# A change to a kernel

A Trainium2 kernel in raw Bass. Each change is traced through the code before it is run; then its result is given, and at the end why.

## The inputs

From the reference program:

~~~python
kernel_name = 'mk_gnn_ffn_d2_gnn_r8_6d3f58'
~~~

The reference program's inputs, by name, type and shape:

~~~text
x: float32 [1250, 512]
src: int32 [41250]
dst: int32 [41250]
edge_attr_512: float32 [41250, 512]
L0_gnn_Wm: float32 [512, 512]
L0_gnn_bm: float32 [512]
L0_gnn_Wu: float32 [512, 1024]
L0_gnn_bu: float32 [512]
L0_gnn_gamma: float32 [512]
L0_gnn_beta: float32 [512]
L0_ffn_router_w: float32 [8, 512]
L0_ffn_w1_all: float32 [8, 256, 512]
L0_ffn_b1_all: float32 [8, 256]
L0_ffn_w2_all: float32 [8, 512, 256]
L0_ffn_b2_all: float32 [8, 512]
L1_gnn_eps: float32 []
L1_gnn_W1: float32 [512, 1024]
L1_gnn_b1: float32 [1024]
L1_gnn_g1: float32 [1024]
L1_gnn_be1: float32 [1024]
L1_gnn_W2: float32 [1024, 512]
L1_gnn_b2: float32 [512]
L1_gnn_g2: float32 [512]
L1_gnn_be2: float32 [512]
L1_ffn_gfc1_w: float32 [512, 512]
L1_ffn_gfc1_b: float32 [512]
L1_ffn_gfc2_w: float32 [8, 512]
L1_ffn_gfc2_b: float32 [8]
L1_ffn_W1: float32 [256, 512]
L1_ffn_b1: float32 [256]
L1_ffn_W2: float32 [512, 256]
L1_ffn_b2: float32 [512]
L1_ffn_ln_g: float32 [512]
L1_ffn_ln_b: float32 [512]
L1_ffn_tv_W1: float32 [8, 256, 512]
L1_ffn_tv_b1: float32 [8, 256]
L1_ffn_tv_W2: float32 [8, 512, 256]
L1_ffn_tv_b2: float32 [8, 512]
L1_ffn_tv_ln_g: float32 [8, 512]
L1_ffn_tv_ln_b: float32 [8, 512]
~~~

## The kernel

This version passes the check below. Parts that the changes do not touch are left out, as marked.

~~~python
from contextlib import ExitStack
import concourse.bass as bass
from concourse import mybir
F32 = mybir.dt.float32
F32R = mybir.dt.float32r
F16 = mybir.dt.float16
BF16 = mybir.dt.bfloat16
I32 = mybir.dt.int32
U32 = mybir.dt.uint32
ALU = mybir.AluOpType
ACT = mybir.ActivationFunctionType
AX = mybir.AxisListType.X
P = 128
NODES, D, EDGES = 1250, 512, 41250
TILES, TP = 10, 125
KT = D // P
GROUP = 4
SLOTS = 3
WIN = 20
BATCHES = -(-EDGES // (GROUP * P))
TABLE = BATCHES + 7
ROWS_IN = BATCHES + SLOTS
NPAD = 1280
SRC_PAD = 1250
QSTEP = 2000
# ... lines 26 to 32 stand in the diff
HID = 1024
EPS = 1e-5
MERGE = 0.03
COLS = [(0, 417), (417, 417), (834, 416)]
NC3 = len(COLS)
ADDED_LAST = 2
SPANS = [(0, 500), (500, 500), (1000, 250)]
F32R_SAFE = 2048
CONVERT = ("act", "dve", "act", "dve", "act", "dve", "act", "pool", "pool", "pool")
BANKS = 8
CHUNK = 384
SUB = CHUNK // P
EXPERT_ROWS = -(-NODES // CHUNK) * CHUNK
# ... lines 46 to 52 stand in the diff
                  ("be2", 4), ("gfc1_b", 4)]:
    VEC[_name] = (_at, _at + _n)
# ... lines 55 to 72 stand in the diff
    jobs += [("down", o, c) for o in range(KT) for c in range(NC3)]
# ... lines 74 to 79 left out
    jobs = []
# ... lines 81 to 95 left out
def gnn_ffn_kernel(nc, a, out, counts, slots):
    job_number = psum_jobs()
    norm_number = norm_calls()
    with ExitStack() as ctx:
        def sb(name, shape, dt=F32):
            return ctx.enter_context(nc.sbuf_tensor(name, shape, dt))
        def sem(name):
            return ctx.enter_context(nc.semaphore(name))
        XR = sb("X", [P, TILES * D])
        H = sb("H", [TP, TILES, D])
        HT = sb("HT", [P, KT, NODES])
        with nc.sbuf_tensor("AT", [P, TILES * NPAD], F32R) as AT:
            pass
# ... lines 109 to 115 stand in the diff
        ident = sb("ident", [P, P])
        vec = sb("vec", [P, NVEC])
        small = sb("small", [P, 208])
        rng = sb("rng", [2, TABLE + 8], I32)
        AT3 = AT[0:TP, :].rearrange("p (s n) -> p s n", s=TILES)
        ATX = late[0:TP, :].rearrange("p (s n) -> p s n", s=TILES)
        def view(region, at, parts, *shape):
            n = 1
            for s in shape:
                n *= s
            v = region[0:parts, at:at + n]
            if len(shape) == 2:
                return v.rearrange("p (a b) -> p a b", a=shape[0])
            return v
        X = view(XR, 0, TP, TILES, D)
        ZT = view(U, 0, P, KT, NPAD)
        UP = KT * NPAD
# ... lines 133 to 138 left out
        sums = [slot_view(XR, 4480, 128, s) for s in range(SLOTS)]
# ... lines 140 to 153 left out
        base_wide = view(U, UP + 2357, TABLE, P)
# ... lines 155 to 165 stand in the diff
        top_v = route(0, TILES, EXPERTS)
# ... lines 167 to 185 left out
        router_w = sb("router_w", [P, KT, EXPERTS])
# ... lines 187 to 199 stand in the diff
        back = [[view(U, t * D, TP, D), view(HTf, t * D, TP, D) if t < TILES - 1 else view(U, UP, TP, D)] for t in range(TILES)]
# ... lines 201 to 214 left out
        psum = [ctx.enter_context(nc.psum_tensor(f"psum{b}", [P, 512], F32)) for b in range(BANKS)]
        ln_st = sb("ln_st", [TP, TILES, 6])
        ln_mv = sb("ln_mv", [TP, TILES, 2])
        ln_rs = sb("ln_rs", [TP, TILES])
        ln_ve = sb("ln_ve", [TP, TILES])
        ln_nm = sb("ln_nm", [TP, TILES])
# ... lines 221 to 230 stand in the diff
        ch_ve = small[:, 37:38]
# ... lines 232 to 242 left out
        depth = small[0:1, 12:13]
# ... lines 244 to 246 left out
        ones = small[:, 80:208]
        def Q(t):
            return job_number[t]
        idx_in, x_in, vec_in, wmsg_in, wupd_in, rows_in = (sem(n) for n in (
# ... lines 251 to 253 left out
        tables = sem("tables")
# ... lines 255 to 261 stand in the diff
        hot_ready = [sem(f"hot_ready{s}") for s in range(SLOTS)]
        sums_full = [sem(f"sums_full{s}") for s in range(SLOTS)]
        sums_copied = [sem(f"sums_copied{s}") for s in range(SLOTS)]
# ... lines 265 to 285 left out
        counts_done, counts_safe, counts_stored, counts_restored = (sem(n) for n in (
# ... lines 287 to 294 stand in the diff
        over_ready = sem("over_ready")
        split_hi, split_lo, split_used = sem("split_hi"), sem("split_lo"), sem("split_used")
        h2_ready, h3_ready = sem("h2_ready"), sem("h3_ready")
# ... lines 298 to 328 left out
        def wait_converted(eng, s):
            eng.wait_ge(converted[CONVERT[s]], CONVERT[0:s + 1].count(CONVERT[s]))
# ... lines 331 to 365 left out
        def full(eng, job, loops=0):
            n = Q(job)
            eng.wait_ge(bank_full[n % BANKS], loops + (n // BANKS + 1))
        def emptied(eng, job):
            n = Q(job)
            eng.wait_ge(bank_free[n % BANKS], n // BANKS + 1)
        def spans_under(c, w, spans):
            return [q for q, (c0, w0) in enumerate(spans) if c0 < c + w and c < c0 + w0]
        def bank(job):
            return psum[Q(job) % BANKS]
        def frees(ins, job):
            ins.then_inc(bank_free[Q(job) % BANKS], 1)
        def tile(ap, t):
            return ap[:, :, t * TP:(t + 1) * TP]
# ... lines 380 to 386 left out
        def _(sp):
# ... lines 388 to 393 left out
            sp.dma_start(eps_in, a["eps"].broadcast_to([TP, 1])).then_inc(vec_in, 16)
            x_rows = a["x"].rearrange("(t p) d -> p t d", p=TP)
# ... lines 396 to 401 stand in the diff
                for s in range(SLOTS):
                    if not (isinstance(i, int) and i == 0 and s == 0):
                        sp.wait_ge(counts_full[s], i + 1)
                        load_rows(s, sp.snap(place.at() * (GROUP * P)))
# ... lines 406 to 421 stand in the diff
            over_reg = sp.alloc_register("over")
# ... lines 423 to 433 left out
                sp.wait_ge(counts_restored, 16)
# ... lines 435 to 441 stand in the diff
                sp.dma_start(moe_w2[s], a["moe_w2"][bass.ds(e, 1), :, :, :].rearrange("e p k f -> p (e k) f")).then_inc(moe_in[s], 16)
# ... lines 443 to 486 left out
            for t in range(TILES):
# ... lines 488 to 491 left out
                sp.dma_start(out[t * TP:t * TP + MAIN, :], X[0:MAIN, t, :]).then_inc(stored, 16)
                sp.dma_start(out[t * TP + MAIN:(t + 1) * TP, :], X[MAIN:TP, t, :]).then_inc(stored, 16)
# ... lines 494 to 499 stand in the diff
            pl.affine_select(out=ident[:, :], in_=ident[:, :], compare_op=ALU.not_equal, fill=1.0, base=0,
# ... lines 501 to 515 left out
            pl.affine_select(out=tri[:, :], in_=tri[:, :], compare_op=ALU.is_gt, fill=0.0, base=0,
# ... lines 517 to 525 stand in the diff
                pl.wait_ge(var_ready, norm_number[name, i] + 1)
                if name in ("up", "down"):
                    o, v = ch_rstd, ch_ve
                else:
                    o, v = ln_rs[:, i:i + 1], ln_ve[:, i:i + 1]
                pl.tensor_tensor(o, v, minus_half[0:v.shape[0], :], ALU.pow).then_inc(inv_std_ready, 1)
            def scale_and_shift(name, t):
                inv_std(name, t)
                pl.wait_ge(inv_std_ready, norm_number[name, t] + 1)
                pl.tensor_tensor(ln_nb[:, t:t + 1], ln_nm[:, t:t + 1], ln_rs[:, t:t + 1], ALU.mult).then_inc(shift_ready, 1)
# ... lines 536 to 538 left out
            for s in range(TILES):
# ... lines 540 to 545 stand in the diff
                                          H[:, t, :], None).then_inc(scattered, 16)
            waiting = []
            for t in range(TILES):
# ... lines 549 to 557 stand in the diff
                        waiting += ts
                if waiting:
                    scatter(waiting.pop(0))
# ... lines 561 to 571 stand in the diff
            for t in range(TILES):
# ... lines 573 to 588 left out
            emptied(pl, ("rows", 2))
# ... lines 590 to 597 stand in the diff
                if 1 <= t <= TILES - ADDED_LAST:
                    pl.wait_ge(y_ready, t)
                    pl.tensor_tensor(X[:, t - 1, :], X[:, t - 1, :], H[:, t - 1, :], ALU.add).then_inc(out_ready, 1)
# ... lines 601 to 608 stand in the diff
                ac.wait_ge(shift_ready, layer * TILES + t + 1)
                nc.scalar.activation(H[:, t, :], src, ACT.Identity, scale=ln_rs[:, t:t + 1],
                                     bias=ln_nb[:, t:t + 1]).then_inc(ready, 1)
# ... lines 612 to 615 left out
            def split_half(layer, k):
                r, s = divmod(k, TILES)
                at = half_slot(ac, layer, k)
                if layer * 2 * TILES + k >= 2 * GROUP:
                    ac.wait_ge(split_lo, layer * 2 * TILES + k - 2 * GROUP + 1)
                nc.scalar.activation(hi_half[0:TP, at, :], H[:, s, r * 256:(r + 1) * 256], ACT.Copy).then_inc(split_hi, 1)
            n_rounds = rounds(ac)
# ... lines 623 to 634 stand in the diff
                    copy_sums(s, i)
            ac.wait_ge(counts_safe, 1)
            for s in range(TILES):
                if CONVERT[s] == "act":
                    to, ex = in_place(s)
# ... lines 640 to 665 stand in the diff
            n_rounds = chunk_rounds(ac)
            for s in range(2):
                ac.sem_inc(hid_ready[s], 1)
            with ac.Fori(0, n_rounds) as i:
                for s in range(2):
                    for m in range(2):
                        ac.wait_ge(hid_full[s], i * 2 + (m + 1))
                        nc.scalar.activation(hidden[s][:, m, :], psum[4 + m][:, 0:CHUNK], ACT.Relu,
                                             bias=moe_w1[s][:, KT * FF + m:KT * FF + m + 1]).then_inc(hid_ready[s], 1)
# ... lines 675 to 681 stand in the diff
# ... lines 682 to 706 left out
            for job in h3_jobs():
# ... lines 708 to 714 stand in the diff
                if job[0] == "gate_hidden":
# ... lines 716 to 718 left out
                    nc.scalar.activation(bank(job)[:, 0:w], bank(job)[:, 0:w], ACT.Relu, bias=vec[:, g0 + o:g0 + o + 1],
# ... lines 720 to 726 stand in the diff
# ... lines 727 to 738 left out
        def _(ve):
# ... lines 740 to 742 left out
            def did(ins):
                steps[0] += 1
                ins.then_inc(dve, 1)
            def settle():
                ve.wait_ge(dve, steps[0])
            def chain(ins):
                did(ins)
                settle()
            def layer_norm_stats(src, t, negated=False):
                chain(nc.vector.bn_stats(ln_st[:, t, :], src))
                chain(nc.vector.bn_aggr(ln_mv[:, t, :], ln_st[:, t, :]))
                if negated:
                    nc.vector.tensor_scalar(ln_nm[:, t:t + 1], ln_mv[:, t, 0:1], -1.0, None, ALU.mult)
                nc.vector.tensor_scalar(ln_ve[:, t:t + 1], ln_mv[:, t, 1:2], EPS, None, ALU.add).then_inc(var_ready, 1)
            def normalize(dst, src, name, t):
                ve.wait_ge(inv_std_ready, norm_number[name, t] + 1)
                return nc.vector.tensor_scalar(dst, src, ln_mv[:, t, 0:1], ln_rs[:, t:t + 1], ALU.subtract, ALU.mult)
# ... lines 760 to 837 left out
            nc.vector.scalar_tensor_tensor(out=covers, in0=lows, scalar=high[0:BATCHES, :], in1=starts_after,
                                           op0=ALU.is_le, op1=ALU.mult).then_inc(cover_ready, 1)
# ... lines 840 to 862 stand in the diff
                    to, ex = in_place(s)
                    nc.vector.tensor_copy(to, ex).then_inc(converted["dve"], 1)
            def split_half(layer, k):
                r, s = divmod(k, TILES)
                at = half_slot(ve, layer, k)
# ... lines 868 to 872 left out
            for r in range(2):
                for q, (c, w) in enumerate(SPANS):
                    for f in range(2):
# ... lines 876 to 878 left out
                        frees(nc.vector.tensor_tensor(z, bank(job)[:, 0:w], z, ALU.add), job)
# ... lines 880 to 896 stand in the diff
                logits = bank(job)[0:TP, 0:len(ts) * EXPERTS].rearrange("p (t e) -> p t e", t=len(ts))
# ... lines 898 to 916 left out
            def place(g, ts):
# ... lines 918 to 932 left out
                for k in range(2):
                    ins = nc.vector.scalar_tensor_tensor(out=place_of[k][:, these], in0=top_f[:, these, k], scalar=float(EXPERT_ROWS),
# ... lines 935 to 939 left out
# ... lines 940 to 976 stand in the diff
                return v.unsqueeze(2).broadcast_to([TP, TILES, EXPERTS])
# ... lines 978 to 1072 left out
            for w, tv, ready in merges:
                if ready is w2m_ready:
                    ve.wait_ge(landed["tv_w2"], 16)
                for e in range(EXPERTS):
                    ins = nc.vector.scalar_tensor_tensor(out=w, in0=tv[e], scalar=gB[:, e:e + 1], in1=w,
# ... lines 1078 to 1088 left out
            for t in range(TILES):
# ... lines 1090 to 1093 left out
                    residual(t + 1)
# ... lines 1095 to 1101 stand in the diff
                nc.vector.tensor_tensor(X[:, t, :], X[:, t, :], H[:, t, :], ALU.add).then_inc(last_ready, 1)
        @block.tensor
        def _(pe):
# ... lines 1105 to 1107 left out
            def take(job, loops=0):
                n = Q(job)
                if n >= BANKS:
                    pe.wait_ge(bank_free[n % BANKS], loops + n // BANKS)
                return psum[n % BANKS]
            def fills(ins, job):
                ins.then_inc(bank_full[Q(job) % BANKS], 1)
            def product(job, out_ap, pairs, loops=0):
                take(job, loops)
                for i, (l, r) in enumerate(pairs):
                    mm = nc.tensor.matmul(out_ap, l, r, start=(i == 0), stop=(i == len(pairs) - 1))
                fills(mm, job)
# ... lines 1120 to 1122 left out
            nc.tensor.transpose(psum[1][0:TABLE, 0:P], b_max, ident[:, :]).then_inc(table_T, 1)
            pe.wait_ge(tables, 2)
# ... lines 1125 to 1130 stand in the diff
                pe.wait_ge(flushed[s], i + 1)
                for j in range(GROUP):
                    for f in range(KT):
                        mm = nc.tensor.matmul(psum[s][HOT * f:HOT * (f + 1), 0:P], dst_hot[s][:, j, :],
                                              edge_rows[s][:, j * D + f * P:j * D + (f + 1) * P], start=(j == 0),
                                              stop=(j == GROUP - 1), tile_position=(0, HOT * f))
                mm.then_inc(sums_full[s], 1)
                for j in range(GROUP):
# ... lines 1139 to 1158 stand in the diff
                                                 ident[0:TP, 0:TP])
                    mm.then_inc(h0_T, 1)
            with pe.Fori(SIDE, n_rounds) as i:
                for s in range(SLOTS):
# ... lines 1163 to 1193 stand in the diff
                                for q, (c, w) in enumerate(SPANS):
                                    job = (name, r, q, f)
                                    opens = s == 0 and part is hi_half
                                    b = take(job) if opens else bank(job)
# ... lines 1198 to 1208 stand in the diff
                        for f in range(2):
# ... lines 1210 to 1214 left out
            for r in range(2):
                counts_product("agg_in", 0, r)
                for q, (c, w) in enumerate(SPANS):
                    for f in range(2):
# ... lines 1219 to 1235 stand in the diff
                    mm = nc.tensor.transpose(b[:, f * TP:(f + 1) * TP], H[:, t, f * P:(f + 1) * P], ident[0:TP, 0:TP])
                fills(mm, job)
            def route(g, ts):
                job = ("router", g)
                take(job)
                for t in ts:
# ... lines 1242 to 1248 stand in the diff
                pe.wait_ge(picked, g + 1)
# ... lines 1250 to 1252 left out
                for j, t in enumerate(ts):
                    nc.tensor.matmul(b[0:TP, j * EXPERTS:(j + 1) * EXPERTS], tri[:, :], routed[:, t, :], start=False, stop=False,
                                     skip_group_check=True)
                    mm = nc.tensor.matmul(b[0:TP, (j + 1) * EXPERTS:(n + 1) * EXPERTS].rearrange("p (t e) -> p t e", e=EXPERTS),
                                          ones_b[:, :], routed[:, t:t + 1, :].broadcast_to([TP, n - j, EXPERTS]),
# ... lines 1258 to 1270 stand in the diff
                            pe.wait_ge(landed["router_w"], 16)
                        route(g, ts)
# ... lines 1273 to 1283 stand in the diff
            for g in range(len(GROUPS)):
# ... lines 1285 to 1470 left out
~~~

## The check

Each version is built for the chip and then run in the instruction-level simulator with its race detector on. The run must end, and the outputs must be finite and agree with the reference within bounds. A version can fail by a data race, a semaphore race, a deadlock, NaN or inf, wrong values, a read of memory that it has not written, or a refusal by the build. The simulator fills memory that was never written with NaN and refuses most reads of bytes that still belong to an earlier tile.

## Change 1, to the kernel above

~~~diff
--- before.py
+++ after.py
@@ -26,7 +26,7 @@
 STEPS = 64
 VISITS_MAX = (BATCHES * STEPS + 2) // SLOTS
 HOT = 32
-SIDE = 14
+SIDE = 26
 MAIN = 112
 TO_INT = 12582912.0
 EXPERTS, FF = 8, 256
@@ -46,7 +46,9 @@
 SLOT_ROWS = (EXPERTS + 1) * EXPERT_ROWS
 CHUNKS_MAX = EXPERTS + (2 * NODES - EXPERTS) // CHUNK
 W1_COLS = KT * FF + 2
-GROUPS = [(range(0, 3), 5, 6), (range(3, 6), 8, 9), (range(6, 8), 10, 11), (range(8, 10), 12, 12)]
+GROUPS = [(range(0, 3), 6, 7), (range(3, 6), 9, 10), (range(6, 8), 11, 12), (range(8, 10), 13, 13)]
+LAG = 3
+JOINT_AT, ROW_AT, OWN_AT, OWN = 3, 3 + KT * KT, 3 + KT * KT + KT, KT + 1
 VEC = {}
 _at = 0
 for _name, _n in [("bm", 4), ("b1", 8), ("g1", 8), ("be1", 8), ("b2", 4), ("g2", 4),
@@ -55,18 +57,16 @@
     _at += _n
 NVEC = _at
 def psum_jobs():
-    jobs = [("joint_w", k) for k in range(KT)] + [("joint_b",)]
-    jobs += [("deg", q) for q in range(3)]
-    jobs += [("agg_in", 0, c, f) for c in range(NC3) for f in range(2)]
-    jobs += [("deg_T",)]
+    jobs = [("agg_in", 0, c, f) for c in range(NC3) for f in range(2)]
+    jobs += [("deg",), ("deg_T",)]
     jobs += [("agg_in", 1, c, f) for c in range(NC3) for f in range(2)]
-    for t in range(TILES + 2):
+    for t in range(TILES + LAG):
         if t < TILES:
             jobs.append(("update", t))
         jobs += [("router", g) for g, (_, at, _) in enumerate(GROUPS) if at == t]
         jobs += [("rank", g) for g, (_, _, at) in enumerate(GROUPS) if at == t]
-        if t >= 2:
-            jobs.append(("h1_T", t - 2))
+        if t >= LAG:
+            jobs.append(("h1_T", t - LAG))
     jobs += [("router", len(GROUPS) - 1), ("rank", len(GROUPS) - 1)]
     jobs += [("gin", r, c, f) for r in range(2) for c in range(NC3) for f in range(2)]
     jobs += [("up", h, c) for h in range(8) for c in range(NC3)]
@@ -109,7 +109,7 @@
         late = sb("late", [P, TILES * NPAD])
         U = sb("U", [P, 8 * NODES])
         W = sb("W", [P, 8192])
-        rows = sb("rows", [TP, 3, D])
+        rows = sb("rows", [P, 3, D])
         with nc.sbuf_tensor("hi", [P, GROUP, D], F32R) as hi, nc.sbuf_tensor("lo", [P, GROUP, D], F32R) as lo:
             pass
         spare = sb("spare", [P, 2 * GROUP * D])
@@ -155,11 +155,9 @@
         above = view(U, UP + 2485, TABLE, STEPS)
         starts_after = view(U, 7680, BATCHES, BATCHES)
         covers = view(U, 7768, BATCHES, BATCHES)
-        joint_w = view(U, UP, P, KT, D)
-        joint_b = view(W, 0, TP, D)
+        joint_b = view(W, 6144, TP, D)
         bmB = view(W, 7424, P, KT, P)
-        degB = view(W, 6144, P, NODES)
-        recB = degB
+        deg_rows = view(W, 6656, 2 * HOT + 1, 4 * TP)
         def route(at, *shape):
             return view(W, 7396 + at, TP, *shape)
         moe_b2 = [view(W, 2048 + s * D, P, D) for s in range(2)]
@@ -187,13 +185,17 @@
         UT = view(U, 0, P, 8, NODES)
         eyeps = view(U, UP + 4700, TP, TP)
         w_msg = view(W, 0, P, KT, D)
+        joint = [w_msg[:, :, i * P:(i + 1) * P] for i in range(KT)]
         w_upd = view(W, 2048, P, 8, D)
-        upd = [view(U, UP + 2048 + s * D, TP, D) for s in range(2)]
-        act_out = [view(U, UP + 2048 + (2 + s) * D, TP, D) for s in range(2)]
-        moe_w1 = [U[:, UP:UP + W1_COLS], W[:, 4096:4096 + W1_COLS]]
+        upd = [view(U, UP + s * D, TP, D) for s in range(2)]
+        act_out = [view(U, UP + (2 + s) * D, TP, D) for s in range(2)]
+        moe_w1 = [U[:, UP + 2048:UP + 2048 + W1_COLS], W[:, 4096:4096 + W1_COLS]]
         moe_w2 = [view(W, s * 1024, P, 2, D) for s in range(2)]
         tok = [view(spare, s * SUB * D, P, SUB, D) for s in range(2)]
         HTf = HT[:, :, :].rearrange("p k n -> p (k n)")
+        h0T = [view(HTf, t * KT * TP, P, KT, TP) for t in range(TILES)]
+        own = [view(U, 7849 + t * D, TP, D) if t < 4 else view(HTf, (t - 4) * D, TP, D) for t in range(TILES)]
+        h1T = [view(HTf, 3072 + t % LAG * KT * TP, P, KT, TP) for t in range(TILES)]
         tokT = [view(HTf, s * KT * CHUNK, P, KT, CHUNK) for s in range(2)]
         hidden = [view(U, s * 2 * CHUNK, P, 2, CHUNK) for s in range(2)]
         moe_o = [view(U, 1536 + s * SUB * D, P, SUB, D) for s in range(2)]
@@ -221,10 +223,10 @@
         ln_nb = sb("ln_nb", [TP, TILES])
         bn_scale = sb("bn_scale", [P, 12])
         bn_shift = sb("bn_shift", [P, 12])
-        some = sb("some", [TP, TILES])
+        deg_inv = sb("deg_inv", [TP, TILES])
         rng_f = sb("rng_f", [2, TABLE])
         zeros = sb("zeros", [P, D], BF16)
-        ones_r = sb("ones_r", [P, P], F32R)
+        one_r = sb("one_r", [P, P], F32R)
         ch_stats = small[:, 16:34]
         ch_mv = small[:, 34:36]
         ch_rstd = small[:, 36:37]
@@ -255,7 +257,7 @@
         table_T = sem("table_T")
         rng_ready = sem("rng_ready")
         zeroed = sem("zeroed")
-        ones_r_set = sem("ones_r_set")
+        one_r_set = sem("one_r_set")
         h0_ready, h0_T, h0_copied = sem("h0_ready"), sem("h0_T"), sem("h0_copied")
         rows_landed = [sem(f"edge_rows_landed{s}") for s in range(SLOTS)]
         keys_ready = [sem(f"keys_ready{s}") for s in range(SLOTS)]
@@ -287,8 +289,9 @@
             "counts_done", "counts_safe", "counts_stored", "counts_restored"))
         converted = {n: sem(f"converted_by_{n}") for n in ("act", "dve", "pool")}
         var_ready, inv_std_ready = sem("var_ready"), sem("inv_std_ready")
-        mean_ready, bmB_ready = sem("mean_ready"), sem("bmB_ready")
-        gelu_in, gelu_done = sem("gelu_in"), sem("gelu_done")
+        bmB_ready = sem("bmB_ready")
+        gelu_done, beta_added = sem("gelu_done"), sem("beta_added")
+        side_full, side_copied = sem("side_full"), sem("side_copied")
         h1_ready, pair_b1_set = sem("h1_ready"), sem("pair_b1_set")
         logits_in, exp_done, carried = sem("logits_in"), sem("exp_done"), sem("carried")
         xh_done, bias_done = sem("xh_done"), sem("bias_done")
@@ -396,6 +399,9 @@
             def load_x(to):
                 sp.dma_start(to[0:MAIN, :, :], x_rows[0:MAIN, :, :]).then_inc(x_in, 16)
                 sp.dma_start(to[MAIN:TP, :, :], x_rows[MAIN:TP, :, :]).then_inc(x_in, 16)
+            load_x(H)
+            sp.dma_start(w_msg, a["w_msg"]).then_inc(wmsg_in, 16)
+            sp.dma_start(w_upd, a["w_upd"]).then_inc(wupd_in, 16)
             n_rounds = rounds(sp)
             place = Place(sp)
             def one_round(i):
@@ -406,16 +412,10 @@
                     place.advance()
             for i in range(SIDE):
                 one_round(i)
-                if i == 0:
-                    load_x(H)
-                if i == 4:
-                    sp.dma_start(w_msg, a["w_msg"]).then_inc(wmsg_in, 16)
-                if i == 5:
-                    sp.dma_start(w_upd, a["w_upd"]).then_inc(wupd_in, 16)
+                if i == 3:
+                    sp.dma_start(rows[:, :, :], a["rows"].unsqueeze(0).broadcast_to([P, 3, D])).then_inc(rows_in, 16)
                 if i == 6:
                     sp.dma_start(router_w[:, :, :], a["router_w"]).then_inc(landed["router_w"], 16)
-                if i in (7, 8, 9):
-                    sp.dma_start(rows[:, i - 7, :], a["rows"][i - 7:i - 6, :].broadcast_to([TP, D])).then_inc(rows_in, 16)
             with sp.Fori(SIDE, n_rounds) as i:
                 one_round(i)
             sp.wait_ge(over_ready, 1)
@@ -435,7 +435,7 @@
             load_x(X)
             sp.dma_start(slots.rearrange("(p r) (h d) -> p (r h) d", p=P, h=2), zeros[:, :].bitcast(F32).unsqueeze(1)
                          .broadcast_to([P, 2 * SLOT_ROWS // P, D // 2])).then_inc(cleared, 16)
-            sp.wait_ge(gelu_in, TILES)
+            emptied(sp, ("update", TILES - 1))
             def load_weights(s, e):
                 sp.dma_start(moe_w1[s], a["moe_w1"][bass.ds(e, 1), :, :].rearrange("e p n -> p (e n)")).then_inc(moe_in[s], 16)
                 sp.dma_start(moe_b2[s], a["moe_b2"][bass.ds(e, 1), :].broadcast_to([P, D])).then_inc(moe_in[s], 16)
@@ -494,6 +494,7 @@
             sp.wait_ge(stored, 32 * TILES)
         @block.gpsimd
         def _(pl):
+            pl.memset(U[:, 0:KT * NPAD], 0.0).then_inc(zeroed, 1)
             pl.memset(ident[:, :], 0.0).then_inc(pool, 1)
             pl.memset(minus_half, -0.5).then_inc(pool, 1)
             pl.wait_ge(pool, 2)
@@ -517,9 +518,6 @@
                              pattern=[[1, TP]], channel_multiplier=-1).then_inc(consts, 1)
             pl.iota(chunk_steps, pattern=[[CHUNK, 4]], base=0, channel_multiplier=0,
                     allow_small_or_imprecise_dtypes=True).then_inc(consts, 1)
-            pl.memset(U[:, 0:KT * NPAD], 0.0).then_inc(zeroed, 1)
-            for s in range(4):
-                pl.memset(ATX[:, s, :], 0.0).then_inc(zeroed, 1)
             pl.wait_ge(vec_in, 32)
             pl.tensor_scalar(eps1, eps_in, 1.0, None, ALU.add).then_inc(pool, 1)
             def inv_std(name, i):
@@ -540,6 +538,10 @@
                 if CONVERT[s] == "pool":
                     to, ex = in_place(s)
                     pl.tensor_copy(to, ex).then_inc(converted["pool"], 1)
+            pl.wait_ge(rows_in, 16)
+            pl.wait_ge(x_in, 64)
+            for t in range(TILES):
+                pl.tensor_tensor(X[:, t, :], X[:, t, :], rows[0:TP, 2, :], ALU.add).then_inc(beta_added, 1)
             def scatter(t):
                 for k in range(2):
                     pl.indirect_dma_start(slots[:, :], bass.IndirectOffsetOnAxis(ap=place_of[k][:, t:t + 1], axis=0),
@@ -549,9 +551,9 @@
                 inv_std("update", t)
                 if waiting:
                     scatter(waiting.pop(0))
-                inv_std("x1", t)
+                scale_and_shift("x1", t)
                 for g, (ts, _, at) in enumerate(GROUPS):
-                    if at == t + 1:
+                    if at == t + 2:
                         if g == 0:
                             pl.wait_ge(cleared, 16)
                         pl.wait_ge(placed, g + 1)
@@ -561,11 +563,11 @@
             for t in waiting:
                 scatter(t)
             for g, (ts, _, at) in enumerate(GROUPS):
-                if at > TILES:
+                if at > TILES + 1:
                     pl.wait_ge(placed, g + 1)
                     for t in ts:
                         scatter(t)
-            full(pl, ("update", TILES - 1))
+            emptied(pl, ("update", TILES - 1))
             pl.wait_ge(pool, 6)
             pl.tensor_scalar(eyeps, ident[0:TP, 0:TP], eps1, None, ALU.mult).then_inc(pool, 1)
             pl.wait_ge(moe_landed, 1)
@@ -590,8 +592,8 @@
             for t in range(TILES):
                 pl.wait_ge(h3_ready, t + 1)
                 emptied(pl, ("h3_T", t))
-                pl.tensor_tensor(H[:, t, :], H[:, t, :], rows[:, 0, :], ALU.add).then_inc(bias_done, 1)
-                pl.tensor_tensor(X[:, t, :], X[:, t, :], rows[:, 2, :], ALU.add).then_inc(bias_done, 1)
+                pl.tensor_tensor(H[:, t, :], H[:, t, :], rows[0:TP, 0, :], ALU.add).then_inc(bias_done, 1)
+                pl.tensor_tensor(X[:, t, :], X[:, t, :], rows[0:TP, 2, :], ALU.add).then_inc(bias_done, 1)
             for t in range(TILES + 1):
                 if t < TILES:
                     inv_std("y", t)
@@ -601,8 +603,9 @@
         @block.scalar
         def _(ac):
             ac.wait_ge(dve, 2)
-            nc.scalar.activation(ones_r[:, :], ones, ACT.Copy).then_inc(ones_r_set, 1)
-            for s in range(4, TILES):
+            for at, w, src in ((0, 64, zeros), (64, 1, ones), (65, 63, zeros)):
+                nc.scalar.activation(one_r[:, at:at + w], src[:, 0:1].broadcast_to([P, w]), ACT.Copy).then_inc(one_r_set, 1)
+            for s in range(TILES):
                 nc.scalar.activation(ATX[:, s, :], zeros[0:TP, 0:1].broadcast_to([TP, NPAD]), ACT.Copy).then_inc(zeroed, 1)
             ac.wait_ge(vec_in, 32)
             def normalized(layer, t, src, ready):
@@ -623,12 +626,25 @@
             for i in range(SIDE):
                 for s in range(SLOTS):
                     copy_sums(s, i)
-                if 2 <= i <= TILES + 1:
-                    normalized(0, i - 2, H[:, i - 2, :], h0_ready)
-                if i >= 4:
-                    t = i - 4
+                    v = i * SLOTS + s
+                    if JOINT_AT <= v < ROW_AT and (v - JOINT_AT) % KT == KT - 1:
+                        n = (v - JOINT_AT) // KT
+                        ac.wait_ge(side_full, n + 1)
+                        nc.scalar.activation(joint[n], psum[6][:, :].rearrange("p (k c) -> p k c", k=KT), ACT.Copy)\
+                          .then_inc(side_copied, 1)
+                    if v == OWN_AT - 1:
+                        ac.wait_ge(side_full, KT + 1)
+                        nc.scalar.activation(joint_b, psum[6][0:TP, :], ACT.Copy).then_inc(side_copied, 1)
+                    if OWN_AT <= v < OWN_AT + OWN * TILES and (v - OWN_AT) % OWN == OWN - 1:
+                        t = (v - OWN_AT) // OWN
+                        ac.wait_ge(side_full, KT + 2 + t)
+                        nc.scalar.activation(own[t], psum[6][0:TP, :], ACT.Copy).then_inc(side_copied, 1)
+                if 1 <= i <= TILES:
+                    normalized(0, i - 1, H[:, i - 1, :], h0_ready)
+                if 3 <= i <= TILES + 2:
+                    t = i - 3
                     ac.wait_ge(h0_T, t + 1)
-                    nc.scalar.activation(tile(HT, t), psum[7][:, 0:KT * TP].rearrange("p (k n) -> p k n", k=KT),
+                    nc.scalar.activation(h0T[t], psum[7][:, 0:KT * TP].rearrange("p (k n) -> p k n", k=KT),
                                          ACT.Copy).then_inc(h0_copied, 1)
             with ac.Fori(SIDE, n_rounds) as i:
                 for s in range(SLOTS):
@@ -640,26 +656,21 @@
                     nc.scalar.activation(to, ex, ACT.Copy).then_inc(converted["act"], 1)
             for k in range(2 * GROUP):
                 split_half(0, k)
-            for k in range(KT):
-                job = ("joint_w", k)
-                full(ac, job)
-                frees(nc.scalar.activation(joint_w[:, k, :], bank(job)[:, :], ACT.Copy), job)
-            full(ac, ("joint_b",))
-            frees(nc.scalar.activation(joint_b, bank(("joint_b",))[0:TP, :], ACT.Copy), ("joint_b",))
-            for q in range(3):
-                w = min(4, TILES - 4 * q) * TP
-                full(ac, ("deg", q))
-                frees(nc.scalar.activation(degB[:, q * 500:q * 500 + w], bank(("deg", q))[:, 0:w], ACT.Copy), ("deg", q))
             for k in range(2 * GROUP, 2 * TILES):
                 split_half(0, k)
-            for t in range(TILES + 2):
+                if k == TILES + 4:
+                    full(ac, ("deg",))
+                    frees(nc.scalar.activation(deg_rows, bank(("deg",))[0:2 * HOT + 1, 0:4 * TP], ACT.Copy), ("deg",))
+            for t in range(TILES + LAG):
                 if t < TILES:
-                    ac.wait_ge(gelu_in, t + 1)
+                    emptied(ac, ("update", t))
                     nc.scalar.activation(act_out[t % 2], upd[t % 2], ACT.Gelu).then_inc(gelu_done, 1)
-                if t >= 2:
-                    job = ("h1_T", t - 2)
+                if 2 <= t < TILES + 2:
+                    normalized(1, t - 2, X[:, t - 2, :], h1_ready)
+                if t >= LAG:
+                    job = ("h1_T", t - LAG)
                     full(ac, job)
-                    frees(nc.scalar.activation(tile(HT, t - 2), bank(job)[:, 0:KT * TP].rearrange("p (k n) -> p k n", k=KT),
+                    frees(nc.scalar.activation(h1T[t - LAG], bank(job)[:, 0:KT * TP].rearrange("p (k n) -> p k n", k=KT),
                                                ACT.Copy), job)
             ac.wait_ge(logits_in, 1)
             nc.scalar.activation(top_v, top_v, ACT.Exp).then_inc(exp_done, 1)
@@ -675,7 +686,7 @@
             for k in range(TILES + 5):
                 for t in (0, 1) if k == 0 else (k + 1,):
                     if t < TILES:
-                        normalized(1, t, X[:, t, :], h2_ready)
+                        normalized(2, t, X[:, t, :], h2_ready)
                 if k < TILES:
                     ac.wait_ge(h2_ready, k + 1)
                 split_half(1, k)
@@ -708,7 +719,7 @@
                 if job[0] == "h3_T":
                     for t in (0, 1) if job[1] == 0 else (job[1] + 1,):
                         if t < TILES:
-                            normalized(2, t, X[:, t, :], h3_ready)
+                            normalized(3, t, X[:, t, :], h3_ready)
                     full(ac, job)
                     frees(nc.scalar.activation(tile(HT, job[1]), bank(job)[:, 0:KT * TP].rearrange("p (k n) -> p k n", k=KT),
                                                ACT.Copy), job)
@@ -720,7 +731,7 @@
                                          accum_out=gsum[:, 3 * o + q:3 * o + q + 1]).then_inc(bank_free[Q(job) % BANKS], 1)
             for r in range(3):
                 full(ac, ("rows", r))
-                frees(nc.scalar.activation(rows[:, r, :], bank(("rows", r))[0:TP, :], ACT.Copy), ("rows", r))
+                frees(nc.scalar.activation(rows[0:TP, r, :], bank(("rows", r))[0:TP, :], ACT.Copy), ("rows", r))
             full(ac, ("b1m",))
             frees(nc.scalar.activation(b1m, bank(("b1m",))[:, 0:2], ACT.Copy), ("b1m",))
             emptied(ac, ("b1m",))
@@ -840,23 +851,23 @@
             ve.wait_ge(zeroed, TILES + 1)
             for i in range(SIDE):
                 one_round(i)
+                if i == 0:
+                    ve.wait_ge(x_in, 32)
+                    ve.wait_ge(vec_in, 32)
+                    bm = vec[:, VEC["bm"][0]:VEC["bm"][1]]
+                    nc.vector.tensor_copy(bmB, bm.unsqueeze(2).broadcast_to([P, KT, P])).then_inc(bmB_ready, 1)
                 if i == 1:
-                    ve.wait_ge(x_in, 32)
-                if i == 2:
                     ve.wait_ge(cover_full, 1)
-                    chain(nc.vector.tensor_reduce(depth, psum[6][0:1, 0:BATCHES], AX, ALU.max))
+                    chain(nc.vector.tensor_reduce(depth, psum[7][0:1, 0:BATCHES], AX, ALU.max))
                     chain(nc.vector.tensor_scalar(depth, depth, float(F32R_SAFE // (GROUP * P)), None, ALU.is_gt))
                     nc.vector.tensor_copy(over, depth).then_inc(over_ready, 1)
-                if 1 <= i <= TILES:
-                    layer_norm_stats(H[:, i - 1, :], i - 1, negated=True)
+                if i < TILES:
+                    layer_norm_stats(H[:, i, :], i, negated=True)
             with ve.Fori(SIDE, n_rounds) as i:
                 one_round(i)
             for s in range(SLOTS):
                 ve.wait_ge(flushed[s], n_rounds + 1)
             ve.sem_inc(counts_done, 1)
-            bm = vec[:, VEC["bm"][0]:VEC["bm"][1]]
-            ve.wait_ge(vec_in, 32)
-            nc.vector.tensor_copy(bmB, bm.unsqueeze(2).broadcast_to([P, KT, P])).then_inc(bmB_ready, 1)
             ve.wait_ge(counts_safe, 1)
             for s in range(TILES):
                 if CONVERT[s] == "dve":
@@ -880,17 +891,10 @@
                 if r == 0:
                     for k in range(TILES + 5, 2 * TILES):
                         split_half(0, k)
-                    full(ve, ("deg_T",))
-                    frees(nc.vector.tensor_scalar(some[:, :], bank(("deg_T",))[0:TP, 0:TILES], 0.0, None, ALU.is_gt), ("deg_T",))
-                    chain(nc.vector.tensor_scalar(recB, degB, 1.0, None, ALU.max))
-                    chain(nc.vector.reciprocal(recB, recB))
-            for q, (c, w) in enumerate(COLS):
-                for f in range(KT):
-                    for span in spans_under(c, w, SPANS):
-                        emptied(ve, ("agg_in", f // 2, span, f % 2))
-                    nc.vector.tensor_tensor(ZT[:, f, c:c + w], ZT[:, f, c:c + w], recB[:, c:c + w], ALU.mult)\
-                      .then_inc(mean_ready, 1)
-            emptied(ve, ("joint_b",))
+            full(ve, ("deg_T",))
+            chain(nc.vector.tensor_scalar(deg_inv[:, :], bank(("deg_T",))[0:TP, 0:TILES], 1.0, None, ALU.max))
+            frees(nc.vector.reciprocal(deg_inv[:, :], deg_inv[:, :]), ("deg_T",))
+            emptied(ve, ("deg_T",))
             def choose(g, ts):
                 job = ("router", g)
                 full(ve, job)
@@ -940,37 +944,34 @@
                 ve.wait_ge(carried, g + 1)
                 ve.sem_inc(bank_free[Q(job) % BANKS], 1)
             chain(nc.vector.memset(carry, 0.0))
-            ve.wait_ge(rows_in, 48)
-            ve.wait_ge(x_in, 64)
-            for t in range(TILES + 2):
+            ve.wait_ge(rows_in, 16)
+            for t in range(TILES + LAG):
                 g = act_out[(t - 1) % 2]
                 if 1 <= t <= TILES:
                     ve.wait_ge(gelu_done, t)
                     chain(nc.vector.tensor_tensor(g, g, H[:, t - 1, :], ALU.add))
                     layer_norm_stats(g, t - 1)
-                if t >= 2:
-                    normalize(H[:, t - 2, :], X[:, t - 2, :], "x1", t - 2).then_inc(h1_ready, 1)
+                    did(nc.vector.scalar_tensor_tensor(out=g, in0=g, scalar=ln_mv[:, t - 1, 0:1], in1=rows[0:TP, 1, :],
+                                                       op0=ALU.subtract, op1=ALU.mult))
                 if t < TILES:
                     job = ("update", t)
                     full(ve, job)
-                    frees(nc.vector.scalar_tensor_tensor(out=upd[t % 2], in0=joint_b, scalar=some[:, t:t + 1],
-                                                         in1=bank(job)[0:TP, :], op0=ALU.mult, op1=ALU.add), job)
-                    emptied(ve, job)
-                    nc.vector.tensor_tensor(upd[t % 2], upd[t % 2], rows[:, 0, :], ALU.add).then_inc(gelu_in, 1)
+                    frees(nc.vector.scalar_tensor_tensor(out=upd[t % 2], in0=bank(job)[0:TP, :], scalar=deg_inv[:, t:t + 1],
+                                                         in1=own[t], op0=ALU.mult, op1=ALU.add), job)
                 if 1 <= t <= TILES:
                     x = X[:, t - 1, :]
-                    chain(normalize(g, g, "update", t - 1))
-                    chain(nc.vector.tensor_tensor(g, g, rows[:, 1, :], ALU.mult))
-                    chain(nc.vector.tensor_tensor(g, g, rows[:, 2, :], ALU.add))
-                    chain(nc.vector.tensor_tensor(x, x, g, ALU.add))
-                    layer_norm_stats(x, t - 1)
+                    ve.wait_ge(inv_std_ready, norm_number["update", t - 1] + 1)
+                    ve.wait_ge(beta_added, t)
+                    settle()
+                    chain(nc.vector.scalar_tensor_tensor(out=x, in0=g, scalar=ln_rs[:, t - 1:t], in1=x, op0=ALU.mult, op1=ALU.add))
+                    layer_norm_stats(x, t - 1, negated=True)
                 for g, (ts, routed_at, placed_at) in enumerate(GROUPS):
                     if placed_at == t:
                         place(g, ts)
                     if routed_at == t:
                         choose(g, ts)
             for g, (ts, _, placed_at) in enumerate(GROUPS):
-                if placed_at > TILES + 1:
+                if placed_at > TILES + 2:
                     choose(g, ts)
                     place(g, ts)
             def per_node(v):
@@ -1095,7 +1096,7 @@
                 settle()
                 chain(nc.vector.bn_aggr(ln_mv[:, t, :], ln_st[:, t, :]))
                 nc.vector.tensor_scalar(ln_ve[:, t:t + 1], ln_mv[:, t, 1:2], EPS, None, ALU.add).then_inc(var_ready, 1)
-                nc.vector.scalar_tensor_tensor(out=h, in0=h, scalar=ln_mv[:, t, 0:1], in1=rows[:, 1, :],
+                nc.vector.scalar_tensor_tensor(out=h, in0=h, scalar=ln_mv[:, t, 0:1], in1=rows[0:TP, 1, :],
                                                op0=ALU.subtract, op1=ALU.mult).then_inc(y_scaled, 1)
             for t in range(TILES - ADDED_LAST, TILES):
                 ve.wait_ge(y_ready, t + 1)
@@ -1125,6 +1126,35 @@
             nc.tensor.matmul(psum[2][:, 0:TABLE], base_wide, ident[0:TABLE, 0:TABLE], start=True, stop=True).then_inc(table_T, 1)
             pe.wait_ge(tables, 3)
             nc.tensor.transpose(psum[3][0:2, 0:TABLE], stat, ident[0:TABLE, 0:TABLE]).then_inc(table_T, 1)
+            def beside(v):
+                if JOINT_AT <= v < ROW_AT:
+                    n, k = divmod(v - JOINT_AT, KT)
+                    if v == JOINT_AT:
+                        pe.wait_ge(wmsg_in, 16)
+                        pe.wait_ge(wupd_in, 16)
+                    left, right, ends = w_msg[:, k, n * P:(n + 1) * P], w_upd[:, KT + k, :], KT
+                elif ROW_AT <= v < OWN_AT:
+                    n, k = KT, v - ROW_AT
+                    if k == 0:
+                        pe.wait_ge(bmB_ready, 1)
+                    left, right, ends = bmB[:, k, 0:TP], w_upd[:, KT + k, :], KT
+                elif OWN_AT <= v < OWN_AT + OWN * TILES:
+                    t, k = divmod(v - OWN_AT, OWN)
+                    n = KT + 1 + t
+                    if k == 0:
+                        pe.wait_ge(h0_copied, t + 1)
+                    if k < KT:
+                        left, right, ends = h0T[t][:, k, :], w_upd[:, k, :], OWN
+                    else:
+                        pe.wait_ge(rows_in, 16)
+                        left, right, ends = ones[0:1, 0:TP], rows[0:1, 0, :], OWN
+                else:
+                    return
+                if k == 0 and n > 0:
+                    pe.wait_ge(side_copied, n)
+                mm = nc.tensor.matmul(psum[6][0:left.shape[-1], :], left, right, start=(k == 0), stop=(k == ends - 1))
+                if k == ends - 1:
+                    mm.then_inc(side_full, 1)
             def visit(s, i):
                 pe.wait_ge(rows_landed[s], i * 16 + 16)
                 pe.wait_ge(hot_ready[s], i + 1)
@@ -1139,20 +1169,24 @@
                     mm = nc.tensor.matmul(psum[SLOTS + s][0:TP, 0:TILES * WIN], src_hot[s][:, j, :], key_hot[s][:, j, :],
                                           start=(j == 0), stop=(j == GROUP - 1))
                 mm.then_inc(counts_full[s], 1)
+                if isinstance(i, int):
+                    beside(i * SLOTS + s)
                 pe.wait_ge(sums_copied[s], i + 1)
                 nc.tensor.transpose(psum[s][:, P:2 * P], sums[s], ident[:, :]).then_inc(sums_T[s], 1)
             n_rounds = rounds(pe)
             for i in range(SIDE):
                 for s in range(SLOTS):
                     visit(s, i)
-                if i == 1:
+                if i == 0:
                     pe.wait_ge(cover_ready, 1)
-                    nc.tensor.matmul(psum[6][0:1, 0:BATCHES], ones[0:BATCHES, 0:1], covers, start=True,
+                    nc.tensor.matmul(psum[7][0:1, 0:BATCHES], ones[0:BATCHES, 0:1], covers, start=True,
                                      stop=True).then_inc(cover_full, 1)
-                if 3 <= i <= TILES + 2:
-                    t = i - 3
+                if 2 <= i <= TILES + 1:
+                    t = i - 2
                     pe.wait_ge(h0_ready, t + 1)
-                    if t >= 1:
+                    if t == 0:
+                        pe.wait_ge(over_ready, 1)
+                    else:
                         pe.wait_ge(h0_copied, t)
                     for f in range(KT):
                         mm = nc.tensor.transpose(psum[7][:, f * TP:(f + 1) * TP], H[:, t, f * P:(f + 1) * P],
@@ -1163,31 +1197,27 @@
                     visit(s, i)
             pe.wait_ge(counts_done, 1)
             pe.wait_ge(h0_copied, TILES)
-            pe.wait_ge(wmsg_in, 16)
-            pe.wait_ge(wupd_in, 16)
-            for i in range(KT):
-                job = ("joint_w", i)
-                product(job, bank(job)[:, :], [(w_msg[:, k, i * P:(i + 1) * P], w_upd[:, KT + k, :]) for k in range(KT)])
-            pe.wait_ge(bmB_ready, 1)
-            job = ("joint_b",)
-            product(job, bank(job)[0:TP, :], [(bmB[:, k, 0:TP], w_upd[:, KT + k, :]) for k in range(KT)])
+            pe.wait_ge(side_copied, KT + 1 + TILES)
             pe.wait_ge(over_ready, 1)
             over_reg = pe.alloc_register("over")
             pe.reg_load(over_reg, over)
-            pe.wait_ge(ones_r_set, 1)
+            pe.wait_ge(one_r_set, 3)
             def degrees(left, right):
-                for q, (c, w) in enumerate(SPANS):
-                    job = ("deg", q)
-                    product(job, bank(job)[:, 0:w], [(left[0:TP, :], right[:, s, c:c + w]) for s in range(TILES)])
+                b = take(("deg",))
+                for s in range(TILES):
+                    for q in (1, 2, 0):
+                        c, w = SPANS[q]
+                        one = left[0:TP, 64 - HOT * q:min(129 - HOT * q, P)]
+                        mm = nc.tensor.matmul(b[0:one.shape[-1], 0:w], one, right[:, s, c:c + w],
+                                              start=(s == 0 and q == 1), stop=(s == TILES - 1 and q == 0), skip_group_check=True)
+                fills(mm, ("deg",))
             def counts_product(name, layer, r):
                 many = pe.snap(over_reg, min_val=0, max_val=1)
                 with pe.If(many == 0):
-                    if layer == 0 and r == 0:
-                        for s in range(TILES):
-                            wait_converted(pe, s)
-                        degrees(ones_r, AT3)
                     for s in range(TILES):
                         n = (layer * 2 + r) * TILES + s
+                        if layer == 0 and r == 0:
+                            wait_converted(pe, s)
                         for part, ready in ((hi_half, split_hi), (lo_half, split_lo)):
                             pe.wait_ge(ready, n + 1)
                             for f in range(2):
@@ -1198,11 +1228,13 @@
                                     mm = nc.tensor.matmul(b[:, 0:w], part[0:TP, n % (2 * GROUP), f * P:(f + 1) * P],
                                                           AT3[:, s, c:c + w], start=opens, stop=False, skip_group_check=True)
                         mm.then_inc(split_used, 1)
+                    if layer == 0 and r == 0:
+                        degrees(one_r, AT3)
                 with pe.If(many > 0):
                     pe.sem_inc(split_used, TILES)
                     if layer == 0 and r == 0:
                         pe.wait_ge(counts_restored, 16)
-                        degrees(ones, ATX)
+                        degrees(one_r[:, :].bitcast(F32), ATX)
                     if layer == 1:
                         pe.wait_ge(h2_ready, TILES)
                     for q, (c, w) in enumerate(SPANS):
@@ -1219,17 +1251,14 @@
                         job = ("agg_in", r, q, f)
                         fills(nc.tensor.matmul(bank(job)[:, 0:1], zeros[:, 0:P], zeros[:, 0:1], start=False, stop=True,
                                                skip_group_check=True), job)
-                if r == 0:
-                    job = ("deg_T",)
-                    b = take(job)
-                    for q in range(3):
-                        emptied(pe, ("deg", q))
-                    for t in range(TILES):
-                        mm = nc.tensor.matmul(b[0:TP, t:t + 1], degB[0:1, t * TP:(t + 1) * TP], ones[0:1, 0:1], start=True, stop=True)
-                    fills(mm, job)
-            for i in range(KT):
-                emptied(pe, ("joint_w", i))
-            emptied(pe, ("joint_b",))
+            job = ("deg_T",)
+            b = take(job)
+            emptied(pe, ("deg",))
+            for t in range(TILES):
+                q, at = divmod(t, 4)
+                mm = nc.tensor.matmul(b[0:TP, t:t + 1], deg_rows[HOT * q:HOT * q + 1, at * TP:(at + 1) * TP],
+                                      ones[HOT * q:HOT * q + 1, 0:1], start=True, stop=True)
+            fills(mm, job)
             def transposed(job, t):
                 b = take(job)
                 for f in range(KT):
@@ -1242,7 +1271,7 @@
                     emptied(pe, ("h1_T", t))
                     for k in range(KT):
                         mm = nc.tensor.matmul(bank(job)[0:TP, (t - ts[0]) * EXPERTS:(t - ts[0] + 1) * EXPERTS],
-                                              HT[:, k, t * TP:(t + 1) * TP], router_w[:, k, :], start=(k == 0), stop=(k == KT - 1))
+                                              h1T[t][:, k, :], router_w[:, k, :], start=(k == 0), stop=(k == KT - 1))
                 fills(mm, job)
             def rank(g, ts):
                 n = len(ts)
@@ -1258,13 +1287,20 @@
                                           start=False, stop=(j == n - 1), skip_group_check=True)
                 fills(mm, ("rank", g))
             pe.wait_ge(consts, 7)
-            for t in range(TILES + 2):
+            for t in range(TILES + LAG):
                 if t < TILES:
+                    q, at = divmod(t, 4)
+                    for r in range(2):
+                        for f in range(2):
+                            emptied(pe, ("agg_in", r, q, f))
                     job = ("update", t)
-                    pe.wait_ge(mean_ready, KT * (spans_under(t * TP, TP, COLS)[-1] + 1))
-                    product(job, bank(job)[0:TP, :],
-                            [(src[:, k, t * TP:(t + 1) * TP], w[:, k, :])
-                             for src, w in ((HT, w_upd), (ZT, joint_w)) for k in range(KT)])
+                    b = take(job)[0:TP, :]
+                    nc.tensor.matmul(b, deg_rows[HOT * q:HOT * q + 1, at * TP:(at + 1) * TP], joint_b[HOT * q:HOT * q + 1, :],
+                                     start=True, stop=False)
+                    for k in range(KT):
+                        mm = nc.tensor.matmul(b.rearrange("p (k c) -> p k c", k=KT), ZT[:, k, t * TP:(t + 1) * TP], joint[k],
+                                              start=False, stop=(k == KT - 1))
+                    fills(mm, job)
                 for g, (ts, routed_at, placed_at) in enumerate(GROUPS):
                     if routed_at == t:
                         if g == 0:
@@ -1273,11 +1309,11 @@
                 for g, (ts, routed_at, placed_at) in enumerate(GROUPS):
                     if placed_at == t:
                         rank(g, ts)
-                if t >= 2:
-                    pe.wait_ge(h1_ready, t - 1)
-                    transposed(("h1_T", t - 2), t - 2)
+                if t >= LAG:
+                    pe.wait_ge(h1_ready, t - LAG + 1)
+                    transposed(("h1_T", t - LAG), t - LAG)
             for g, (ts, _, placed_at) in enumerate(GROUPS):
-                if placed_at > TILES + 1:
+                if placed_at > TILES + 2:
                     route(g, ts)
                     rank(g, ts)
             n_rounds = chunk_rounds(pe)
~~~

### Trace

1. The hunks, in order.
- Constants: `SIDE` 14 to 26; `GROUPS` becomes (0-2, 6, 7), (3-5, 9, 10), (6-7, 11, 12), (8-9, 13, 13); new `LAG = 3` and the side-work offsets.
- `psum_jobs`: joint jobs are gone, one `deg`, `deg_T` and `agg_in` renumbered, `h1_T` delayed to `LAG`.
- Buffers: `rows` on 128 partitions; `joint` in place of `w_msg`; `joint_b` and `deg_rows` in W; `upd`, `act_out`, `moe_w1[0]` moved in U; `h0T`, `own`, `h1T` added.
- Semaphores: `side_full`, `side_copied`, `beta_added`, `one_r_set` added; `gelu_in`, `mean_ready` gone.
- SP: loads move earlier, and one `rows` DMA.
- Pool: U memset first, beta adds into X, `scale_and_shift("x1", t)`, and placement tests `at == t + 2`.
- ACT: ten ATX clears, side copies in bank 6, layer 1 normalization.
- DVE: fused update arithmetic, `deg_inv`, loops to `TILES + LAG`.
- PE: `beside`, new `degrees`, `deg_T`, update product, lagged transposes.

2. Side work trips. `OWN_AT` = 3 + 16 + 4 = 23, and own work ends at v = 72. `SIDE` = 26 gives v up to 77, so all 15 groups fit. First group: v = 3..6, `side_full` 1, ACT copies at v = 6. Tile 0: v = 23..27, `h0_copied` 1 came at ACT i = 3. Last: v = 68..72, `side_full` 15. The PE waits `side_copied` n before reusing bank 6, and 15 before the jobs begin. Bank 6 closes.

3. Does the in-place `joint[n]` destroy weights still needed? Group n reads only columns n·128..n·128+127 of every k, and `side_full` follows all four matmuls. `joint[n]` writes only those columns. Closed.

4. Does `own` overwrite live `h0T`? `own[4]` is HTf 0..511, over `h0T[0]` and `h0T[1]`, written at v = 47, after own groups 0..4. `own[9]` is 2560..3071, over `h0T[5]` and `h0T[6]`, written at v = 72. `own[0..3]` are U 7849..9896, starting where `covers` ends (7768 + 81 = 7849). `eyeps` at 9820 overlaps `own[3]`, but is written after `emptied(pl, ("update", TILES - 1))`. Closed for the printed views; some U views are left out.

5. `zeroed`: one Pool memset plus ten ACT copies is 11, and the DVE waits `TILES + 1` = 11. `one_r_set` gives 3, wait 3. Both close.

6. `degrees`: q = 1 uses columns 32..96, whose column 64 lands in row 32; q = 2 uses 0..64, row 64; q = 0 uses 64..127, row 0. The opening matmul writes 65 rows and 500 columns, so its `first_mm` clears quadrants 0-2 and later ones add. ACT copies 65 × 500, all written. `deg_T` reads rows 0, 32, 64 by `divmod(t, 4)`. These start at different row groups and write bank 7 back to back. The Trainium skill's PSUM page warns that different row tiles must not write one bank at the same time; whether K = 1 operands run here as separate row tiles is not settled by the printed lines. Possible, not certain.

7. Jobs: `agg_in` 0 is 0..5, `deg` 6, `deg_T` 7, `agg_in` 1 is 8..13, `update` 0 is 14 on bank 6. ACT copies `deg` after split k = 14. PE needs only n = 0..9 for `deg`, so that wait ends. `deg_T` comes after r = 1, and DVE waits for it after both r. Closed.

8. Update value: deg·b + Z·joint, times 1/max(deg, 1), plus `own`. A node with degree 0 gets `own` alone. The `joint[k]` order (k c) matches the output view. Closed.

9. `h1T` has three slots. Router 0 at loop 6 reads tiles 0..2 before `h1_T` 3 of the same loop; router 1 at 9 reads 3..5 before `h1_T` 6; router 2 at 11 reads 6 and 7 before `h1_T` 8; `h1_T` 9 at loop 12 reuses slot 0 after tile 6. Matmuls complete in order. Closed.

10. DVE update iteration t, for tile t-1: waits `gelu_done` t, stats with `var_ready`, scaling of g, update t, then
`ve.wait_ge(inv_std_ready, norm_number["update", t - 1] + 1)`, then the X add and x1 stats, and only after that `if placed_at == t: place(g, ts)`. So `place(0)` runs in iteration 7, after the wait for the update of tile 6.

11. Pool trip t: `inv_std("update", t)`, an optional scatter, `scale_and_shift("x1", t)`, then `if at == t + 2` with `pl.wait_ge(placed, g + 1)`. Group 0 has `at` = 7, so the wait falls in trip t = 5. Is `placed` 1 reachable without Pool trip 6?
- By the end of x1 on trip 5, Pool has given `inv_std_ready` 10 (h0) + 6·2 = 22.
- DVE iteration 6 used update 5 (count 21) and then published the x1 variance of tile 5. It also runs `choose(0)`, which needs `h1_T` 0..2 only.
- DVE iteration 7 needs the update of tile 6. With update and x1 alternating, as both printed loops have them, `norm_number` is 22 and the wait is for 23.
- The 23rd increment is in Pool trip t = 6, behind `pl.wait_ge(placed, 1)`.
`norm_calls` itself is left out, but a number that lets DVE pass without tile 6's `inv_std` would contradict Pool's own matching wait on the variance.

12. Does another engine break the cycle? The body of `place` is partly left out, but it is the DVE routine that writes `place_of`, and it is called for group 0 only when t = 7. PE can run rank 0 and ACT can run gelu 6; neither increments `inv_std_ready`. In the old code `at` = 6 with `at == t + 1` also gave Pool trip 5, but DVE placed in iteration 6, which needed only tile 5. Placement moved one iteration later while the Pool wait stayed in trip 5. Pool holds for DVE iteration 7 and DVE holds there for Pool trip 6.

13. Group 1 has the same shape: `at` = 10 puts the Pool wait in trip 8, while DVE iteration 10 needs tile 9. Group 2 at 12 and group 3 at 13 are handled after the loop and close.

14. Remaining places. `act_out[t % 2]` is rewritten only after `emptied(update t)`, which follows the settled X add of tile t-2. ACT layer 1 overwrites H of tile t-2 after DVE added it. `normalized` layers 2 and 3 match the added shift increments of x1. `rows_in` is 16 with a single DMA. `beta_added` is t for tile t-1. These close.

15. Weighing: the Pool-DVE cycle on `placed` and `inv_std_ready` is met on every schedule, at Pool trip 5 and DVE iteration 7. The row-group matter of step 6 would come earlier but is only possible. The forecast is a run that stops with the engines waiting on each other.

Verdict before the run: it deadlocks (chance of passing: 4 in 100).

### Result

The version failed with a data race.

~~~text
PsumBankConflict: PSUM bank conflict (core 0): PE WRITE(psum7) and the earlier PE WRITE(psum7) both use PSUM bank 7, partitions 0-31, and nothing orders them: the earlier instruction is PE instruction #2102 and engine PE is only synchronized with PE instructions through #1996. PSUM collision: two Tensor Engine matmuls from different row tiles (stationary operands at SBUF partitions 0 and 32, tiling mode 32x128) write the same PSUM bank quadrant (partitions 0-124 and 0-124) without ordering. The PE array runs different row tiles of one tiling mode concurrently; on trn2 this is NRT error 1004 (PSUM_COLLISION) at 4 or more fp32 columns per matmul and silently wrong sums at 1-2 columns.
Prior Instruction I-13439 :  PE Matmult out=[dt.float32@psum7_set+3:[[512, 125], [1, 1]]] in=[dt.float32@small_set+80:[[208, 1], [1, 1]], dt.float32@W_set+7031:[[8192, 1], [1, 125]]] start_tensor_calc=True stop_tensor_calc=True tile_size=(32, 128) tile_position=(0, 0) 
Current Instruction I-13440 :  PE Matmult out=[dt.float32@psum7_set+4:[[512, 125], [1, 1]]] in=[dt.float32@small_set+6736:[[208, 1], [1, 1]], dt.float32@W_set+268800:[[8192, 1], [1, 125]]] start_tensor_calc=True stop_tensor_calc=True tile_size=(32, 128) tile_position=(32, 0) 
  Fil
~~~

## Trying a fix

Step 6 of the trace found this fault as a possibility. The message makes it certain: `out` columns 3 and 4 of `psum7` are `deg_T` tiles 3 and 4, at row tiles 0 and 32. One row tile must serve every `q`. Steps 10 to 13 name a second fault, still ahead: Pool's wait on `placed`.

~~~diff
--- before.py
+++ after.py
@@ -554,5 +554,5 @@
                 scale_and_shift("x1", t)
                 for g, (ts, _, at) in enumerate(GROUPS):
-                    if at == t + 2:
+                    if at == t + 1:
                         if g == 0:
                             pl.wait_ge(cleared, 16)
@@ -564,5 +564,5 @@
                 scatter(t)
             for g, (ts, _, at) in enumerate(GROUPS):
-                if at > TILES + 1:
+                if at > TILES:
                     pl.wait_ge(placed, g + 1)
                     for t in ts:
@@ -1257,6 +1257,6 @@
             for t in range(TILES):
                 q, at = divmod(t, 4)
-                mm = nc.tensor.matmul(b[0:TP, t:t + 1], deg_rows[HOT * q:HOT * q + 1, at * TP:(at + 1) * TP],
-                                      ones[HOT * q:HOT * q + 1, 0:1], start=True, stop=True)
+                mm = nc.tensor.matmul(b[0:TP, t:t + 1], deg_rows[:, at * TP:(at + 1) * TP],
+                                      ident[0:2 * HOT + 1, HOT * q:HOT * q + 1], start=True, stop=True)
             fills(mm, job)
             def transposed(job, t):
~~~

Each `deg_T` matmul now contracts 65 partitions from partition 0, and column `HOT * q` of `ident` selects the row, so only one row tile writes bank 7. All 65 × 500 values are written and finite, so the zeros add nothing. Pool now waits in trips 6 and 9, after the `inv_std` that DVE iterations 7 and 10 need, and groups 2 and 3 stay after the loop. The K = 1 opening of `update` and later races, hidden so far, are the remaining risk. Chance of passing: 77 in 100.

The patched version passed the check.

The run confirms that the bank 7 conflict is gone and that the program ends with values in bounds; the patched version was not run on a chip. The patch cures the conflict by arithmetic, with no added wait, and keeps the single `deg` bank and the ten-column `deg_T`. Of the change it takes back only Pool's two tests, to `at == t + 1` and `at > TILES`. The Pool hunks were never run apart, so the run alone does not prove them needed.

## Why change 1 failed

Two matmuls from different row tiles of one tiling mode must not write one bank and quadrant unordered; separate columns do not help. The rule is in the message and on the Trainium skill's PSUM page. The earlier kernel read `degB[0:1, ...]` for every t, so one row tile served all ten columns.

A chip would be harmed: the message gives silently wrong sums at 1-2 fp32 columns, and each of these matmuls writes one.

The trace in hindsight. Step 6 reached the exact lines and the exact rule, then left it as "whether K = 1 operands run here as separate row tiles is not settled by the printed lines". It was settled. The Trainium skill's TensorE page ties the row of the tile position to the partition where the operands start, and `HOT * q` gives 0, 32, 64. The loop has no wait between t = 3 and t = 4, so the conflict was certain. It precedes every update, as step 15 grants, but step 15 was wrong to call it "only possible" and to forecast a deadlock instead of this conflict.

The cycle of steps 10 to 13 recounts correctly from the printed loops, on the likely numbering that step 11 assumes for the left-out `norm_calls`, and on `placed` being raised inside `place`, whose body is partly left out. As a failure it was not run, because the conflict stops the simulator first. The patched version does not have it: Pool's wait for group 0 now stands in trip 6, behind that trip's `inv_std`.

To carry over. When small matmuls of one tiling mode take their operands from different row tiles, as with K = 1 operands at partitions 0, 32 and 64 here, check that no two of them write the same PSUM bank and quadrant unordered, even at different columns. Queue order alone does not order them.
